# A change to a kernel

A Trainium2 kernel in Tile for eight cores. Each change is traced through the code before it is run; then its result is given, and at the end why.

## The inputs

From the reference program:

~~~python
kernel_name = 'mk_cond_seq_d2_seqx_r2_f1f0e5'
~~~

The reference program's inputs, by name, type and shape, before any split over the cores:

~~~text
x: bfloat16 [4, 1024, 576]
cond_1152: bfloat16 [4, 576]
L0_cond_W_qkv: bfloat16 [576, 1728]
L0_cond_b_qkv: bfloat16 [1728]
L0_cond_W_proj: bfloat16 [576, 576]
L0_cond_b_proj: bfloat16 [576]
L0_cond_W_fc1: bfloat16 [576, 2304]
L0_cond_b_fc1: bfloat16 [2304]
L0_cond_W_fc2: bfloat16 [2304, 576]
L0_cond_b_fc2: bfloat16 [576]
L0_cond_W_ada: bfloat16 [576, 3456]
L0_cond_b_ada: bfloat16 [3456]
L1_cond_P: bfloat16 [576, 64]
L1_cond_W: bfloat16 [2016, 576]
L1_cond_b: bfloat16 [2016]
~~~

## The kernel

This version passes the check below.

~~~python
import numpy as np
import concourse.bass as bass
import concourse.tile as tile
from concourse import mybir
from concourse.kernels.custom_comms.operand import DstId, remote_transfer
from concourse.libnrt import (
    TRN2_NUM_CORES_PER_NODE as NODE,
    PhysicalAddress,
    get_dma_mask_from_physical,
    logical_to_physical_core_id,
)
BF = mybir.dt.bfloat16
F32 = mybir.dt.float32
I32 = mybir.dt.int32
ACT = mybir.ActivationFunctionType
ALU = mybir.AluOpType
AX = mybir.AxisListType
C = 576
H = 16
D = 36
FF = 2304
T = 512
NT = 4
KT = 5
GROUPS = [list(range(8))]
KS = [(k * 128, min(128, C - k * 128)) for k in range(KT)]
def partner_table(node_id_4):
    phys_of = [logical_to_physical_core_id(lg, node_id_4, trn_type="TRN2") for lg in range(NODE)]
    t = {}
    for lg, ps in enumerate(phys_of):
        r = lg % 8
        pd = phys_of[lg - r + (r ^ 1)]
        t[ps] = (pd, get_dma_mask_from_physical(ps, pd))
    return t
PARTNER = [partner_table(0), partner_table(1)]
ALIKE = PARTNER[0] == PARTNER[1]
def partner_of(arm):
    return PARTNER[arm.node_id_4 & 1][arm.pa.phys]
def input_shard_spec():
    return {"x": (("core_a", "core_b"), "hbm", None)}
def kernel(tc, ins, outs):
    nc = tc.nc
    out = outs[0]
    x = ins["x"]
    cond = ins["cond_1152"]
    Wqkv, bqkv = ins["L0_cond_W_qkv"], ins["L0_cond_b_qkv"]
    Wproj, bproj = ins["L0_cond_W_proj"], ins["L0_cond_b_proj"]
    Wfc1, bfc1 = ins["L0_cond_W_fc1"], ins["L0_cond_b_fc1"]
    Wfc2, bfc2 = ins["L0_cond_W_fc2"], ins["L0_cond_b_fc2"]
    Wada, bada = ins["L0_cond_W_ada"], ins["L0_cond_b_ada"]
    P_in, W1, b1 = ins["L1_cond_P"], ins["L1_cond_W"], ins["L1_cond_b"]
    n = 64
    eye = np.eye(128, dtype=np.float32)
    su = np.triu(np.ones((n, n), np.float32), 1)
    consts = np.zeros((128, 128 + 64 * 2), np.float32)
    consts[:, :128] = eye
    consts[:n, 128:192] = su
    consts[:n, 192:256] = su.T
    ctab = nc.inline_tensor(consts, "ctab")
    ii = np.arange(n)
    idx = (ii * (n - 1) - ii * (ii - 1) // 2 - ii).astype(np.int32)[:, None]
    itab = nc.inline_tensor(idx, "itab")
    import contextlib
    es = contextlib.ExitStack()
    with es:
        cst = es.enter_context(tc.sbuf_pool(name="cst", bufs=1))
        wrk = es.enter_context(tc.sbuf_pool(name="wrk", bufs=2))
        psS = es.enter_context(tc.psum_pool(name="psS", bufs=2))
        psO = es.enter_context(tc.psum_pool(name="psO", bufs=2))
        psM = es.enter_context(tc.psum_pool(name="psM", bufs=2))
        def mm(o, l, r, start, stop, **kw):
            nc.tensor.matmul(o, l, r, start=start, stop=stop, **kw)
        pid = nc.sync.partition_id()
        ada = cst.tile([64, 8, 7], F32, name="ada")
        Araw = cst.tile([126, 8, 2], F32, name="Araw")
        QK = cst.tile([128, 2, 8, T], BF, name="QK", tag="big")
        KP = cst.tile([128, 8, T], BF, name="KP")
        QT, KO = QK[:, 0], QK[:, 1]
        VP = cst.tile([128, NT, H, 37], BF, name="VP")
        es_cc = es.enter_context(contextlib.ExitStack())
        cc = es_cc.enter_context(tc.collective(replica_groups=GROUPS, shared_outs=[ada[:], Araw[:], KP[:], VP[:]], sems=8))
        next_sem = iter(cc.sems)
        zeros = {}
        def zt(name, groups):
            t_ = cst.tile([128, groups, 64], F32, name=name)
            nc.gpsimd.memset(t_[:], 0.0)
            return t_
        warm = cst.tile([1, 1], F32, name="warm")
        nc.vector.memset(warm[:], 0.0)
        apid = nc.scalar.partition_id()
        c_sb = cst.tile([4, C], BF, name="c_sb")
        nc.sync.dma_start(out=c_sb[:], in_=cond[:, :])
        x_sb = cst.tile([128, NT, C], BF, name="x_sb")
        xr = x[:, :, :].flatten().rearrange("(t p c) -> p t c", p=128, c=C)
        cf = cst.tile([128, 256], F32, name="cf")
        nc.sync.dma_start(out=cf[:], in_=ctab[:, :])
        for t in range(0, NT, 2):
            nc.sync.dma_start(out=x_sb[:, t:t + 2, :], in_=xr[:, t:t + 2, :])
        Wa = cst.tile([128, KT, 448], BF, name="Wa")
        aoff = nc.s_assert_within(apid * 448 - (apid // 7) * 128, 0, 3008,
                                  skip_runtime_bounds_check_because="the index is in 0..7, so the start is 448 * index or, for index 7, 3008")
        nc.scalar.dma_start(out=Wa[:, 0:4, :], in_=Wada[0:512, bass.ds(aoff, 448)].rearrange("(k p) c -> p k c", p=128))
        nc.scalar.dma_start(out=Wa[0:64, 4, :], in_=Wada[512:576, bass.ds(aoff, 448)])
        nc.scalar.dma_start(out=Wa[64:65, 4, :], in_=bada[:].rearrange("(o c) -> o c", o=1)[:, bass.ds(aoff, 448)])
        P_sb = cst.tile([128, KT, 64], BF, name="P_sb")
        nc.sync.dma_start(out=P_sb[:, 0:4, :], in_=P_in[0:512, :].rearrange("(k p) c -> p k c", p=128))
        nc.sync.dma_start(out=P_sb[0:64, 4, :], in_=P_in[512:576, :])
        def load_w(name, W, b, cols, eng):
            w = cst.tile([128, KT, cols], BF, name=name, tag=name)
            eng.dma_start(out=w[:, 0:4, :], in_=W[0:512, :].rearrange("(k p) c -> p k c", p=128))
            eng.dma_start(out=w[0:64, 4, :], in_=W[512:576, :])
            eng.dma_start(out=w[64:65, 4, :], in_=b[:].rearrange("(o c) -> o c", o=1))
            return w
        Wq = load_w("Wq", Wqkv, bqkv, 3 * C, nc.sync)
        Wv = cst.tile([126, 2, C], BF, name="Wv")
        nc.sync.dma_start(out=Wv[:], in_=W1[bass.ds(pid * 252, 252), :].rearrange("(m p) c -> p m c", p=126))
        WvT = cst.tile([128, KT, 252], BF, name="WvT")
        nc.sync.dma_start(out=WvT[64:65, 4, :], in_=b1[:].rearrange("(o c) -> o c", o=1)[:, bass.ds(pid * 252, 252)])
        idx_sb = cst.tile([64, 1], I32, name="idx_sb")
        nc.sync.dma_start(out=idx_sb[:], in_=itab[:, :])
        Wp = load_w("Wp", Wproj, bproj, C, nc.sync)
        W1s = load_w("W1s", Wfc1, bfc1, FF, nc.sync)
        W2s = cst.tile([128, 18, C], BF, name="W2s")
        nc.sync.dma_start(out=W2s[:], in_=Wfc2[:, :].rearrange("(k p) c -> p k c", p=128))
        b2b = cst.tile([128, C], BF, name="b2b")
        nc.sync.dma_start(out=b2b[:], in_=bfc2[:].partition_broadcast(128))
        idb = cst.tile([128, 128], BF, name="idb")
        nc.vector.tensor_copy(idb[:], cf[:, 0:128])
        idf = cf[0:64, 0:64]
        MU = cf[0:64, 128:192]
        ML = cf[0:64, 192:256]
        nc.scalar.activation(warm[:], warm[:], ACT.Exp)
        psT = psM.tile([128, KT, 4], BF, name="psT", tag="M")
        for k, (k0, kn) in enumerate(KS):
            nc.tensor.transpose(psT[0:kn, k, :], c_sb[:, k0:k0 + kn], idb[0:4, 0:4])
        cT = cst.tile([128, KT, 4], F32, name="cT")
        eT = cst.tile([128, KT, 4], F32, name="eT")
        nc.vector.memset(cT[:, 4, :], 0.0)
        nc.vector.tensor_copy(cT[:, 0:4, :], psT[:, 0:4, :])
        nc.vector.tensor_copy(cT[0:64, 4, :], psT[0:64, 4, :])
        nc.scalar.activation(eT[:], cT[:], ACT.Exp, scale=-1.0)
        nc.vector.tensor_scalar(eT[:], eT[:], 1.0, None, op0=ALU.add)
        nc.vector.reciprocal(eT[:], eT[:])
        sT = cst.tile([128, KT, 4, 2], BF, name="sT")
        for d in range(2):
            nc.vector.tensor_tensor(sT[:, :, :, d], eT[:], cT[:], op=ALU.mult)
        nc.vector.memset(sT[64:65, 4, :, :], 1.0)
        psA = psM.tile([64, 7, 8], F32, name="psA", tag="M")
        for m in range(7):
            for k in range(KT):
                kn = 128 if k < 4 else 65
                mm(psA[:, m, :], Wa[0:kn, k, m * 64:(m + 1) * 64], sT[0:kn, k].rearrange("p a b -> p (a b)"), k == 0, k == KT - 1)
        ada_src = cst.tile([64, 8, 7], F32, name="ada_src")
        nc.vector.tensor_copy(ada_src[:].rearrange("p s m -> p m s"), psA[:])
        rv = next(next_sem)
        inc = cc.remote_dma_broadcast_einops(ada[:], ada_src[:], remote_sem=rv, rearrange="R p S m -> S p R m")
        cc.wait_inc(rv, inc, acquire=[ada[:]])
        adaf = ada[:].rearrange("p r m -> p (r m)")
        mod = cst.tile([128, 6, KT], F32, name="mod")
        for s in range(6):
            for par in range(2):
                nb = 5 - par
                b0 = 9 * s + par
                dst = mod[64 * par:64 * par + 64, s, 0:nb]
                cols = [b if b < 49 else b + 2 for b in range(b0, b0 + 2 * nb, 2)]
                runs = []
                for i, cidx in enumerate(cols):
                    if runs and cidx == runs[-1][1][-1] + 2:
                        runs[-1][1].append(cidx)
                    else:
                        runs.append((i, [cidx]))
                for i0, rr in runs:
                    addc = 1.0 if s in (1, 4) else 0.0
                    nc.vector.tensor_scalar(mod[64 * par:64 * par + 64, s, i0:i0 + len(rr)],
                                            adaf[:, rr[0]:rr[-1] + 1:2], addc, None, op0=ALU.add)
        mhalf = cst.tile([128, 4], F32, name="mhalf")
        nc.gpsimd.memset(mhalf[:], -0.5)
        def norm(srcs, dsts):
            m = len(srcs)
            mv = wrk.tile([128, 4, 2], F32, name="mv")
            for i, src in enumerate(srcs):
                st = wrk.tile([128, 2, 6], F32, name="st", bufs=4)
                for q in range(2):
                    nc.vector.bn_stats(st[:, q, :], src[:, q * 288:(q + 1) * 288])
                nc.vector.bn_aggr(mv[:, i, :], st[:])
            rs = wrk.tile([128, 4], F32, name="rs")
            ve = wrk.tile([128, 4], F32, name="ve")
            nc.vector.tensor_scalar(ve[:, 0:m], mv[:, 0:m, 1], 1e-6, None, op0=ALU.add)
            nc.gpsimd.tensor_tensor(rs[:, 0:m], ve[:, 0:m], mhalf[:, 0:m], op=ALU.pow)
            for i, (src, dst) in enumerate(zip(srcs, dsts)):
                nc.vector.tensor_scalar(dst, src, mv[:, i, 0:1], rs[:, i:i + 1], op0=ALU.subtract, op1=ALU.mult)
        def to_feat(src, dst, sec, tiles, k, use_act):
            k0, kn = KS[k]
            lo, n = tiles[0] * 128, len(tiles) * 128
            ps = psM.tile([128, n], BF, name="psF", tag="M")
            for i, t in enumerate(tiles):
                nc.tensor.transpose(ps[0:kn, i * 128:(i + 1) * 128], src[:, t, k0:k0 + kn], idb[:])
            d = dst[0:kn, k, lo:lo + n]
            if sec is None:
                if use_act:
                    nc.scalar.copy(d, ps[0:kn, :])
                else:
                    nc.vector.tensor_copy(d, ps[0:kn, :])
            elif use_act:
                nc.scalar.activation(d, ps[0:kn, :], ACT.Identity, bias=mod[0:kn, sec, k:k + 1], scale=mod[0:kn, sec + 1, k:k + 1])
            else:
                nc.vector.tensor_scalar(d, ps[0:kn, :], mod[0:kn, sec + 1, k:k + 1], mod[0:kn, sec, k:k + 1], op0=ALU.mult, op1=ALU.add)
        xn = cst.tile([128, NT, C], BF, name="xn", tag="xn")
        for hf in range(2):
            ts = (2 * hf, 2 * hf + 1)
            norm([x_sb[:, t, :] for t in ts], [xn[:, t, :] for t in ts])
        kp = [128, 128, 128, 128, 65]
        sh = {}
        def small(rows=64, cols=64, name="sm", bufs=3):
            return wrk.tile([rows, cols], F32, name=name, bufs=bufs)
        def zt2(name, groups):
            return [zt(name + str(i), groups) for i in range(2)]
        G = zt("G", 2)
        Wcs = zt2("Wc", 3)
        t1 = zt("t1", 1)
        Fl, Fu, Yt = zt("Fl", 2), zt("Fu", 1), zt("Yt", 2)
        P1t = zt("P1t", 2)
        Lts, Ubs = zt2("Lt", 2), zt2("Ub", 2)
        An, Exs, X2s = zt("An", 2), zt2("Ex", 1), zt2("X2", 3)
        def sq(pool_tag, name, groups=1):
            return psM.tile([128, groups, 64], F32, name=name, tag="M")
        def qr_gen():
            psg = psM.tile([64, 64], F32, name="psg", tag="M")
            for k, (k0, kn) in enumerate(KS):
                mm(psg[:], P_sb[0:kn, k, :], P_sb[0:kn, k, :], k == 0, k == KT - 1)
            nc.vector.tensor_copy(G[0:64, 0, :], psg[:])
            dscr = small(name="dscr")
            dia = cst.tile([64, 1], F32, name="dia")
            nc.vector.tensor_tensor(dscr[:], G[0:64, 0, :], idf, op=ALU.mult)
            nc.vector.reduce_sum(dia[:], dscr[:], axis=AX.X)
            nc.vector.tensor_scalar(dia[:], dia[:], 1e-30, None, op0=ALU.max)
            nc.gpsimd.tensor_tensor(dia[:], dia[:], mhalf[0:64, 0:1], op=ALU.pow)
            cur = 0
            for j in range(2):
                nc.vector.tensor_scalar(Wcs[0][0:64, j, :], idf, dia[:, 0:1], None, op0=ALU.mult)
            MLh = cst.tile([64, 64], F32, name="MLh")
            MUh = cst.tile([64, 64], F32, name="MUh")
            idh = cst.tile([64, 64], F32, name="idh")
            nc.vector.tensor_scalar(idh[:], idf, 0.5, None, op0=ALU.mult)
            nc.vector.tensor_tensor(MLh[:], ML, idh[:], op=ALU.add)
            nc.vector.tensor_tensor(MUh[:], MU, idh[:], op=ALU.add)
            yield
            for it in range(5):
                Wc = Wcs[cur]
                ps1 = sq("M", "ps1")
                mm(ps1[:], G[:], Wc[:, 1, :], True, True)
                nc.vector.tensor_copy(t1[0:64, 0, :], ps1[0:64, 0, :])
                yield
                ps2 = sq("M", "ps2")
                mm(ps2[:], Wc[:, 1:3, :], t1[:, 0, :], True, True)
                E = small(name="E")
                nc.vector.tensor_tensor(E[:], ps2[0:64, 0, :], idf, op=ALU.subtract)
                nc.vector.tensor_tensor(Fl[0:64, 0, :], E[:], MLh[:], op=ALU.mult)
                nc.vector.tensor_tensor(Fu[0:64, 0, :], E[:], MUh[:], op=ALU.mult)
                Yp = small(name="Yp")
                nc.vector.tensor_tensor(Yp[:], idf, Fu[0:64, 0, :], op=ALU.subtract)
                yield
                ps3 = sq("M", "ps3")
                mm(ps3[:], Fl[:], Fu[:, 0, :], True, True)
                nc.vector.tensor_tensor(Yt[0:64, 0, :], Yp[:], ps3[0:64, 0, :], op=ALU.add)
                yield
                ps4 = sq("M", "ps4", 2)
                mm(ps4[:, 0, :], Yt[:], Wc[:, 0, :], True, True)
                mm(ps4[:, 1, :], Wc[:, 0:2, :], Yt[:, 0, :], True, True)
                cur ^= 1
                nc.vector.tensor_copy(Wcs[cur][0:64, 0:2, :], ps4[0:64])
                yield
            Wc = Wcs[cur]
            sh["newton"] = True
            P1f = cst.tile([64, 64], F32, name="P1f")
            nc.vector.tensor_copy(P1f[:], P_sb[0:64, 0, :])
            pst = psM.tile([64, 64], F32, name="pst", tag="M")
            nc.tensor.transpose(pst[:], P1f[:], idf)
            nc.vector.tensor_copy(P1t[0:64, 0, :], pst[:])
            yield
            psq = sq("M", "psq", 2)
            mm(psq[:, 0, :], P1t[:], Wc[:, 1, :], True, True)
            mm(psq[:, 1, :], Wc[:, 1:3, :], P1t[:, 0, :], True, True)
            Qq = cst.tile([64, 2, 64], F32, name="Qq")
            nc.vector.tensor_copy(Qq[:], psq[0:64])
            yield
            rec_u = None
            NSW = 10
            for it in range(NSW):
                Lt, Ub = Lts[it % 2], Ubs[it % 2]
                Ln_, Un = Lts[(it + 1) % 2], Ubs[(it + 1) % 2]
                if it == 0:
                    Rz = Qq
                else:
                    Rz = wrk.tile([64, 2, 64], F32, name="Rz")
                    psc = sq("M", "psc", 2)
                    mm(psc[:, 0, :], Lt[:], Ub[:, 0, :], True, True)
                    mm(psc[:, 1, :], Ub[:], Lt[:, 0, :], True, True)
                    nc.vector.tensor_tensor(Rz[:], Qq[:], psc[0:64], op=ALU.subtract)
                yield
                ds = small(name="ds")
                dq = wrk.tile([64, 1], F32, name="dq")
                nc.vector.tensor_tensor(ds[:], Rz[:, 0, :], idf, op=ALU.mult)
                nc.vector.reduce_sum(dq[:], ds[:], axis=AX.X)
                sg = wrk.tile([64, 1], F32, name="sg", bufs=4)
                nc.vector.tensor_scalar(sg[:], dq[:], 0.0, 0.5, op0=ALU.is_ge, op1=ALU.subtract)
                ud = wrk.tile([64, 1], F32, name="ud", bufs=4)
                nc.vector.tensor_scalar(ud[:], sg[:], 2.0, dq[:, 0:1], op0=ALU.mult, op1=ALU.add)
                if it < NSW - 1:
                    tu = small(name="tu")
                    nc.vector.tensor_tensor(tu[:], Rz[:, 0, :], MU, op=ALU.mult)
                    nc.vector.scalar_tensor_tensor(Un[0:64, 0, :], idf, ud[:, 0:1], tu[:], op0=ALU.mult, op1=ALU.add)
                    rec_n = wrk.tile([64, 1], F32, name="rec_u", bufs=3)
                    nc.vector.reciprocal(rec_n[:], ud[:])
                    if rec_u is None:
                        rec_u = rec_n
                    tl = small(name="tl")
                    nc.vector.tensor_tensor(tl[:], Rz[:, 1, :], MU, op=ALU.mult)
                    if it == 0:
                        nc.vector.tensor_scalar(Ln_[0:64, 0, :], tl[:], rec_u[:, 0:1], None, op0=ALU.mult)
                    else:
                        nc.vector.scalar_tensor_tensor(Ln_[0:64, 0, :], tl[:], rec_u[:, 0:1], Lt[0:64, 0, :], op0=ALU.mult, op1=ALU.add)
                    rec_u = rec_n
                    yield
            sgn = cst.tile([64, 1], F32, name="sgn")
            nc.vector.tensor_scalar(sgn[:], sg[:], -2.0, None, op0=ALU.mult)
            Ws = cst.tile([64, 64], F32, name="Ws")
            nc.vector.tensor_scalar(Ws[:], Wc[0:64, 0, :], sgn[:, 0:1], None, op0=ALU.mult)
            psw = psM.tile([64, 64], F32, name="psw", tag="M")
            nc.tensor.transpose(psw[:], Ws[:], idf)
            WsT = cst.tile([64, 64], BF, name="WsT")
            nc.vector.tensor_copy(WsT[:], psw[:])
            yield
            PT = cst.tile([64, C], BF, name="PT")
            ps = psM.tile([64, C], BF, name="psP", tag="M")
            for k, (k0, kn) in enumerate(KS):
                nc.tensor.transpose(ps[:, k0:k0 + kn], P_sb[0:kn, k, :], idb[0:kn, 0:kn])
            nc.vector.tensor_copy(PT[:], ps[:])
            yield
            U = cst.tile([128, KT, 64], BF, name="U")
            ps = psM.tile([128, KT, 64], F32, name="psU", tag="M")
            for k, (k0, kn) in enumerate(KS):
                mm(ps[0:kn, k, :], PT[:, k0:k0 + kn], WsT[:], True, True)
            nc.vector.tensor_copy(U[:, 0:4, :], ps[:, 0:4, :])
            nc.vector.tensor_copy(U[0:64, 4, :], ps[0:64, 4, :])
            sh["U"] = U
            yield
            UT = cst.tile([64, C], BF, name="UT")
            for h in range(2):
                ps = psM.tile([64, 288], F32, name="psUT", tag="M")
                mm(ps[:], WsT[:], PT[:, 288 * h:288 * h + 288], True, True)
                nc.vector.tensor_copy(UT[:, 288 * h:288 * h + 288], ps[:])
                yield
            sh["UT"] = UT
            yield
        def rot_gen():
            for k, (k0, kn) in enumerate(KS):
                ps = psM.tile([128, 252], BF, name="psW", tag="M")
                for m in range(2):
                    nc.tensor.transpose(ps[0:kn, m * 126:m * 126 + 126], Wv[:, m, k0:k0 + kn], idb[0:126, 0:126])
                nc.vector.tensor_copy(WvT[0:kn, k], ps[0:kn])
                yield
            psv = psM.tile([126, 2, 8], F32, name="psv", tag="M")
            for m in range(2):
                for k in range(KT):
                    mm(psv[:, m, :], WvT[0:kp[k], k, m * 126:m * 126 + 126], sT[0:kp[k], k].rearrange("p a b -> p (a b)"), k == 0, k == KT - 1)
            v_src = cst.tile([126, 8, 2], F32, name="v_src")
            nc.vector.tensor_copy(v_src[:].rearrange("p s m -> p m s"), psv[:])
            inc = cc.remote_dma_broadcast_einops(Araw[:], v_src[:], remote_sem=sem_v, rearrange="R p S m -> S p R m")
            cc.wait_inc(sem_v, inc, acquire=[Araw[:]])
            yield
            yield
            yield
            psvt = psM.tile([16, 126], F32, name="psvt", tag="M")
            nc.tensor.transpose(psvt[:], Araw[:].rearrange("p r m -> p (r m)"), cf[0:126, 0:126])
            vt = cst.tile([16, 126], F32, name="vt")
            nc.vector.tensor_copy(vt[:], psvt[:])
            vd = nc.dram_tensor("vd", [2016], F32)
            nc.sync.dma_start(out=vd[:].rearrange("(a b) -> a b", b=126), in_=vt[:])
            Aup = cst.tile([64, 64], F32, name="Aup")
            nc.vector.memset(Aup[:, 0:1], 0.0)
            nc.gpsimd.indirect_dma_start(out=Aup[:, 1:64], out_offset=None, in_=vd[:].rearrange("(n o) -> n o", o=1),
                                         in_offset=bass.IndirectOffsetOnAxis(ap=idx_sb[:, 0:1], axis=0))
            nc.vector.tensor_tensor(Aup[:], Aup[:], MU, op=ALU.mult)
            for _ in range(6):
                yield
            psa = psM.tile([64, 64], F32, name="psa", tag="M")
            nc.tensor.transpose(psa[:], Aup[:], idf)
            SQ = 6
            DEG = 8
            Ad = small(name="Ad")
            nc.vector.tensor_tensor(Ad[:], psa[:], Aup[:], op=ALU.subtract)
            nc.vector.tensor_scalar(An[0:64, 0, :], Ad[:], 2.0 ** -SQ, None, op0=ALU.mult)
            nc.vector.scalar_tensor_tensor(Exs[0][0:64, 0, :], An[0:64, 0, :], -1.0 / DEG, idf, op0=ALU.mult, op1=ALU.add)
            cur = 0
            yield
            for d in range(DEG - 1, 0, -1):
                ps = sq("M", "pse")
                mm(ps[:], An[:], Exs[cur][:, 0, :], True, True)
                cur ^= 1
                nc.vector.scalar_tensor_tensor(Exs[cur][0:64, 0, :], ps[0:64, 0, :], 1.0 / d, idf, op0=ALU.mult, op1=ALU.add)
                yield
            E = Exs[cur]
            ps = psM.tile([64, 64], F32, name="pset", tag="M")
            nc.tensor.transpose(ps[:], E[0:64, 0, :], idf)
            nc.vector.tensor_copy(X2s[0][0:64, 0, :], E[0:64, 0, :])
            nc.vector.tensor_copy(X2s[0][0:64, 1, :], ps[:])
            yield
            for s in range(SQ):
                X2, Xn = X2s[s % 2], X2s[(s + 1) % 2]
                ps = sq("M", "psx", 2)
                mm(ps[:, 0, :], X2[:, 1:3, :], X2[:, 0, :], True, True)
                mm(ps[:, 1, :], X2[:, 0:2, :], X2[:, 1, :], True, True)
                nc.vector.tensor_copy(Xn[0:64, 0:2, :], ps[0:64])
                yield
            X2 = X2s[SQ % 2]
            while "UT" not in sh:
                yield
            RmT = cst.tile([64, 64], BF, name="RmT")
            nc.vector.tensor_tensor(RmT[:], X2[0:64, 1, :], idf, op=ALU.subtract)
            Mr = cst.tile([64, C], BF, name="Mr")
            for h in range(2):
                ps = psM.tile([64, 288], F32, name="psMr", tag="M")
                mm(ps[:], RmT[:], sh["UT"][:, 288 * h:288 * h + 288], True, True)
                nc.vector.tensor_copy(Mr[:, 288 * h:288 * h + 288], ps[:])
                yield
            sh["Mr"] = Mr
        def gate_gen():
            gb = cst.tile([128, 2, C], BF, name="gb")
            ones = cst.tile([128, 128], BF, name="ones")
            nc.vector.memset(ones[:], 1.0)
            for gi, sec in enumerate((2, 5)):
                for k, (k0, kn) in enumerate(KS):
                    dg = wrk.tile([128, 128], BF, name="dg")
                    nc.vector.tensor_scalar(dg[0:kn, 0:kn], idb[0:kn, 0:kn], mod[0:kn, sec, k:k + 1], None, op0=ALU.mult)
                    ps = psM.tile([128, 128], F32, name="psG", tag="M")
                    mm(ps[:, 0:kn], ones[0:kn, :], dg[0:kn, 0:kn], True, True)
                    nc.vector.tensor_copy(gb[:, gi, k0:k0 + kn], ps[:, 0:kn])
                    yield
            for k in range(KT):
                nc.gpsimd.tensor_tensor(Wp[0:kp[k], k, :], Wp[0:kp[k], k, :], gb[0:kp[k], 0, :], op=ALU.mult)
            for k in range(18):
                nc.gpsimd.tensor_tensor(W2s[:, k, :], W2s[:, k, :], gb[:, 1, :], op=ALU.mult)
                yield
            nc.gpsimd.tensor_tensor(b2b[:], b2b[:], gb[:, 1, :], op=ALU.mult)
            yield
        hT = cst.tile([128, KT, T], BF, name="hT", tag="hT")
        VO = cst.tile([128, NT, H, 37], BF, name="VO")
        O_sb = cst.tile([128, NT, C], BF, name="O_sb")
        OT = cst.tile([128, KT, T], BF, name="OT")
        x1b = cst.tile([128, NT, C], F32, name="x1b")
        xn2 = xn
        nc.gpsimd.memset(VO[:, :, :, 36:37], 1.0)
        nc.gpsimd.memset(hT[64:65, 4, :], 1.0)
        nc.gpsimd.memset(OT[64:65, 4, :], 1.0)
        sem_v = next(next_sem)
        g_qr, g_rot, g_gate = qr_gen(), rot_gen(), gate_gen()
        while "newton" not in sh:
            next(g_qr)
        for k in range(KT):
            to_feat(xn, hT, 0, range(NT), k, k % 2 == 1)
        def qk(p, which):
            dst, base = ((QT, 0), (KO, C))[which]
            ps = psM.tile([128, T], F32, name="psQ", tag="M")
            for k in range(KT):
                for h in range(2):
                    c0 = base + (2 * p + h) * D
                    mm(ps[64 * h:64 * h + 64, :], Wq[0:kp[k], k, c0:c0 + 64], hT[0:kp[k], k, :], k == 0, k == KT - 1)
            nc.vector.tensor_copy(dst[:, p, :], ps[:])
        def vproj(t):
            for h in range(2):
                ps = psM.tile([128, 288], F32, name="psV", tag="M")
                for k in range(KT):
                    mm(ps[:], hT[0:kp[k], k, t * 128:(t + 1) * 128], Wq[0:kp[k], k, 2 * C + 288 * h:2 * C + 288 * h + 288],
                       k == 0, k == KT - 1)
                nc.vector.tensor_copy(VO[:, t, 8 * h:8 * h + 8, 0:36], ps[:].rearrange("p (a d) -> p a d", d=D))
        def exchange(pairs):
            rv = next(next_sem)
            for arm in tc.SwitchCoreId([mybir.EngineType.Pool], n=NODE if ALIKE else 4 * NODE):
                dst, mask = partner_of(arm)
                pa = PhysicalAddress.from_phys(dst)
                engines = [e for e in range(16) if mask >> e & 1]
                share = len(engines) // len(pairs)
                sends = []
                for n_, (d, s) in enumerate(pairs):
                    m = sum(1 << e for e in engines[n_ * share:(n_ + 1) * share])
                    sends.append(remote_transfer(dst_ids=[DstId(rid=pa.rid, pnc=pa.pnc)], dma_engine_mask=m,
                                                 remote_sem=rv.sem, src=s, dst=d))
                cc.remote_dma_fused(sends)
            cc.wait_inc(rv, share * len(pairs), acquire=[d for d, _ in pairs])
        oacc = {}
        def unit(p, hf, own, kt2):
            if (p, hf) not in oacc:
                oacc[p, hf] = psO.tile([128, 2, 2, 37], F32, name="psOa", tag="O")
            oa = oacc[p, hf]
            Ks, Vs = (KO, VO) if own else (KP, VP)
            S = psS.tile([128, 2, 2, 256], F32, name="psS", tag="S")
            for j in range(2):
                kt = 2 * kt2 + j
                for h in range(2):
                    mm(S[:, h, j, :], Ks[64 * h:64 * h + D, p, kt * 128:(kt + 1) * 128], QT[64 * h:64 * h + D, p, hf * 256:hf * 256 + 256],
                       j == 0, True, skip_group_check=True)
            Pt = wrk.tile([128, 2, 2, 256], BF, name="Pt", bufs=4)
            nc.scalar.activation(Pt[:], S[:], ACT.Exp, scale=float(D) ** -0.5)
            for j in range(2):
                for h in range(2):
                    for q in range(2):
                        first = own and kt2 == 0 and j == 0 and h == 0 and q == 0
                        last = (not own) and kt2 == 1 and j == 1 and h == 1 and q == 1
                        mm(oa[:, q, h, :], Pt[:, h, j, q * 128:(q + 1) * 128], Vs[:, 2 * kt2 + j, 2 * p + h, :], first, last, skip_group_check=True)
            if not own and kt2 == 1:
                rec = wrk.tile([128, 2, 2, 1], F32, name="rec")
                nc.vector.reciprocal(rec[:], oa[:, :, :, 36:37])
                nc.vector.tensor_tensor(O_sb[:, 2 * hf:2 * hf + 2, 72 * p:72 * p + 72].rearrange("p q (h d) -> p q h d", h=2), oa[:, :, :, 0:36],
                                        rec[:].broadcast_to([128, 2, 2, 36]), op=ALU.mult)
        def post(hf, act):
            ts = (2 * hf, 2 * hf + 1)
            for k in range(KT):
                to_feat(O_sb, OT, None, ts, k, act and k % 2 == 1)
                yield
            x1s = []
            for t in ts:
                x1 = wrk.tile([128, C], F32, name="x1", bufs=3)
                for h in range(2):
                    ps = psM.tile([128, 288], F32, name="psPr", tag="M")
                    for k in range(KT):
                        mm(ps[:], OT[0:kp[k], k, t * 128:(t + 1) * 128], Wp[0:kp[k], k, 288 * h:288 * h + 288], k == 0, k == KT - 1)
                    nc.vector.tensor_tensor(x1[:, 288 * h:288 * h + 288], ps[:], x_sb[:, t, 288 * h:288 * h + 288], op=ALU.add)
                    yield
                x1s.append(x1)
            norm([x1[:] for x1 in x1s], [xn2[:, t, :] for t in ts])
            for t, x1 in zip(ts, x1s):
                nc.gpsimd.tensor_tensor(x1b[:, t, :], x1[:], b2b[:], op=ALU.add)
            yield
            for k in range(KT):
                to_feat(xn2, h2T, 3, ts, k, act and k % 2 == 1)
                yield
        def step(g, n=1):
            for _ in range(n):
                next(g, None)
        def drain(g):
            for _ in g:
                pass
        def vo_flat(v):
            return v[:].rearrange("p t h d -> p (t h d)")
        def kx(a, b):
            return KP[:, a:b, :].rearrange("p a t -> p (a t)"), KO[:, a:b, :].rearrange("p a t -> p (a t)")
        qk(0, 0)
        qk(0, 1)
        for kt2 in range(2):
            vproj(2 * kt2)
            vproj(2 * kt2 + 1)
            unit(0, 0, True, kt2)
        exchange([kx(0, 1), (vo_flat(VP), vo_flat(VO))])
        qk(1, 0)
        qk(1, 1)
        exchange([kx(1, 2)])
        todo = [(p, w) for p in range(2, 8) for w in range(2)]
        units = []
        units += [(1, 0, True, 0), (1, 0, True, 1)]
        units += [(0, 0, False, 0), (0, 0, False, 1), (1, 0, False, 0), (1, 0, False, 1)]
        for p in range(2, 8):
            units += [(p, 0, o, j) for o in (True, False) for j in range(2)]
        done = 2
        for i, u in enumerate(units):
            unit(*u)
            if todo and u[0] < 8:
                p, w = todo.pop(0)
                qk(p, w)
                if w == 1 and p in (3, 5, 7):
                    exchange([kx(p - 1, p + 1)])
            else:
                step(g_qr)
            step(g_rot)
            step(g_gate)
        h2T = cst.tile([128, KT, T], BF, name="h2T", tag="hT")
        nc.gpsimd.memset(h2T[64:65, 4, :], 1.0)
        g_post = post(0, False)
        n = 0
        for p in range(8):
            for o in (True, False):
                for j in range(2):
                    unit(p, 1, o, j)
                    step(g_qr)
                    step(g_rot)
                    step(g_gate)
                    n += 1
                    if n > 3:
                        step(g_post)
        for g in (g_qr, g_rot, g_gate, g_post):
            drain(g)
        es_cc.close()
        U, Mr = sh["U"], sh["Mr"]
        gT = cst.tile([128, 18, T], BF, name="gT", tag="big")
        evs = [cst.tile([128, 2, 8, C], BF, name="ev0", tag="Wq"), cst.tile([128, 2, 8, C], BF, name="ev1", tag="W1s")]
        cc = es.enter_context(tc.collective(replica_groups=GROUPS, shared_outs=[e[:] for e in evs], sems=4))
        next_sem = iter(cc.sems)
        def fc1(hf, g):
            for m0 in range(0, 18, 4):
                nm = min(4, 18 - m0)
                ps = psS.tile([128, 4, 256], F32, name="psF1", tag="S")
                for j in range(nm):
                    m = m0 + j
                    for k in range(KT):
                        mm(ps[:, j, :], W1s[0:kp[k], k, m * 128:(m + 1) * 128], h2T[0:kp[k], k, hf * 256:hf * 256 + 256], k == 0 and j % 2 == 0, k == KT - 1,
                           skip_group_check=True)
                    step(g)
                nc.scalar.activation(gT[:, m0:m0 + nm, hf * 256:hf * 256 + 256], ps[:, 0:nm, :], ACT.Gelu_apprx_tanh)
        def fc2(t):
            ps = psS.tile([128, 2, 512], F32, name="psF2", tag="S")
            for h in range(2):
                for k in range(18):
                    mm(ps[:, h, 0:288], gT[:, k, t * 128:(t + 1) * 128], W2s[:, k, 288 * h:288 * h + 288], k == 0, k == 17)
            return ps
        def finish(t, ps):
            x2 = wrk.tile([128, C], F32, name="x2")
            nc.vector.tensor_tensor(x2[:].rearrange("p (h c) -> p h c", h=2), ps[:, :, 0:288],
                                    x1b[:, t, :].rearrange("p (h c) -> p h c", h=2), op=ALU.add)
            x2h = wrk.tile([128, C], BF, name="x2h")
            nc.vector.tensor_copy(x2h[:], x2[:])
            yield
            pst2 = psM.tile([128, KT, 128], BF, name="pst2", tag="M")
            for k, (k0, kn) in enumerate(KS):
                nc.tensor.transpose(pst2[0:kn, k, :], x2h[:, k0:k0 + kn], idb[:])
            x2T = wrk.tile([128, KT, 128], BF, name="x2T")
            nc.vector.tensor_copy(x2T[:, 0:4, :], pst2[:, 0:4, :])
            nc.scalar.copy(x2T[0:64, 4, :], pst2[0:64, 4, :])
            yield
            psz = psO.tile([64, 128], F32, name="psz", tag="O")
            for k, (k0, kn) in enumerate(KS):
                mm(psz[:], U[0:kn, k, :], x2T[0:kn, k, :], k == 0, k == KT - 1)
            zT = wrk.tile([64, 128], BF, name="zT")
            nc.vector.tensor_copy(zT[:], psz[:])
            yield
            psr = [psM.tile([128, 288], F32, name="psR", tag="M") for _ in range(2)]
            for h in range(2):
                mm(psr[h][:], zT[:], Mr[:, 288 * h:288 * h + 288], True, True)
            fin = wrk.tile([128, C], BF, name="fin")
            for h in range(2):
                nc.vector.tensor_tensor(fin[:, 288 * h:288 * h + 288], psr[h][:], x2[:, 288 * h:288 * h + 288], op=ALU.add)
            every = evs[t // 2][:, t % 2]
            rv = next(next_sem)
            inc = cc.remote_dma_broadcast_einops(every, fin[:], remote_sem=rv, repeat="R p c -> S p R c")
            cc.wait_inc(rv, inc, acquire=[every])
            ov = out[:, :, :].flatten().rearrange("(r t p c) -> t p r c", r=8, t=NT, p=128)
            nc.sync.dma_start(out=ov[t], in_=every)
        g1 = post(1, True)
        fc1(0, g1)
        drain(g1)
        a0 = fc2(0)
        a1 = fc2(1)
        f0 = finish(0, a0)
        f1 = finish(1, a1)
        def both():
            for g in (f0, f1):
                for _ in g:
                    yield
                yield
        gb_ = both()
        fc1(1, gb_)
        drain(gb_)
        a2 = fc2(2)
        f2 = finish(2, a2)
        a3 = fc2(3)
        drain(f2)
        drain(finish(3, a3))
~~~

## The check

Each version is built for the chip and then run in the instruction-level simulator with its race detector on. The run must end, and the outputs must be finite and agree with the reference within bounds. A version can fail by a data race, a semaphore race, a deadlock, NaN or inf, wrong values, a read of memory that it has not written, or a refusal by the build. The simulator fills memory that was never written with NaN and refuses most reads of bytes that still belong to an earlier tile. Tile gives a tile its slot at its first write; tiles of one tag take their slots in the order in which the code first writes them, while other ready work may be reordered; a deadlock over slots is found when the kernel is built.

## Change 1, to the kernel above

~~~diff
--- before.py
+++ after.py
@@ -66,7 +66,8 @@
         cst = es.enter_context(tc.sbuf_pool(name="cst", bufs=1))
         wrk = es.enter_context(tc.sbuf_pool(name="wrk", bufs=2))
         psS = es.enter_context(tc.psum_pool(name="psS", bufs=2))
-        psO = es.enter_context(tc.psum_pool(name="psO", bufs=2))
+        psO = es.enter_context(tc.psum_pool(name="psO", bufs=1))
+        psC = es.enter_context(tc.psum_pool(name="psC", bufs=1))
         psM = es.enter_context(tc.psum_pool(name="psM", bufs=2))
         def mm(o, l, r, start, stop, **kw):
             nc.tensor.matmul(o, l, r, start=start, stop=stop, **kw)
@@ -94,36 +95,52 @@
         xr = x[:, :, :].flatten().rearrange("(t p c) -> p t c", p=128, c=C)
         cf = cst.tile([128, 256], F32, name="cf")
         nc.sync.dma_start(out=cf[:], in_=ctab[:, :])
-        for t in range(0, NT, 2):
-            nc.sync.dma_start(out=x_sb[:, t:t + 2, :], in_=xr[:, t:t + 2, :])
         Wa = cst.tile([128, KT, 448], BF, name="Wa")
         aoff = nc.s_assert_within(apid * 448 - (apid // 7) * 128, 0, 3008,
                                   skip_runtime_bounds_check_because="the index is in 0..7, so the start is 448 * index or, for index 7, 3008")
         nc.scalar.dma_start(out=Wa[:, 0:4, :], in_=Wada[0:512, bass.ds(aoff, 448)].rearrange("(k p) c -> p k c", p=128))
         nc.scalar.dma_start(out=Wa[0:64, 4, :], in_=Wada[512:576, bass.ds(aoff, 448)])
         nc.scalar.dma_start(out=Wa[64:65, 4, :], in_=bada[:].rearrange("(o c) -> o c", o=1)[:, bass.ds(aoff, 448)])
+        for t in range(0, NT):
+            nc.sync.dma_start(out=x_sb[:, t, :], in_=xr[:, t, :])
+        def load_w(name, W, b, cols, eng, step=4):
+            w = cst.tile([128, KT, cols], BF, name=name, tag=name)
+            load_into(w, W, b, eng, step)
+            return w
+        def load_into(w, W, b, eng, step):
+            for k in range(0, 4, step):
+                eng.dma_start(out=w[:, k:k + step, :], in_=W[128 * k:128 * (k + step), :].rearrange("(k p) c -> p k c", p=128))
+            eng.dma_start(out=w[0:64, 4, :], in_=W[512:576, :])
+            eng.dma_start(out=w[64:65, 4, :], in_=b[:].rearrange("(o c) -> o c", o=1))
+        Wq = load_w("Wq", Wqkv, bqkv, 3 * C, nc.sync, 1)
         P_sb = cst.tile([128, KT, 64], BF, name="P_sb")
         nc.sync.dma_start(out=P_sb[:, 0:4, :], in_=P_in[0:512, :].rearrange("(k p) c -> p k c", p=128))
         nc.sync.dma_start(out=P_sb[0:64, 4, :], in_=P_in[512:576, :])
-        def load_w(name, W, b, cols, eng):
-            w = cst.tile([128, KT, cols], BF, name=name, tag=name)
-            eng.dma_start(out=w[:, 0:4, :], in_=W[0:512, :].rearrange("(k p) c -> p k c", p=128))
-            eng.dma_start(out=w[0:64, 4, :], in_=W[512:576, :])
-            eng.dma_start(out=w[64:65, 4, :], in_=b[:].rearrange("(o c) -> o c", o=1))
-            return w
-        Wq = load_w("Wq", Wqkv, bqkv, 3 * C, nc.sync)
         Wv = cst.tile([126, 2, C], BF, name="Wv")
         nc.sync.dma_start(out=Wv[:], in_=W1[bass.ds(pid * 252, 252), :].rearrange("(m p) c -> p m c", p=126))
         WvT = cst.tile([128, KT, 252], BF, name="WvT")
         nc.sync.dma_start(out=WvT[64:65, 4, :], in_=b1[:].rearrange("(o c) -> o c", o=1)[:, bass.ds(pid * 252, 252)])
         idx_sb = cst.tile([64, 1], I32, name="idx_sb")
         nc.sync.dma_start(out=idx_sb[:], in_=itab[:, :])
-        Wp = load_w("Wp", Wproj, bproj, C, nc.sync)
-        W1s = load_w("W1s", Wfc1, bfc1, FF, nc.sync)
+        Wp = cst.tile([128, KT, C], BF, name="Wp")
+        W1s = cst.tile([128, KT, FF], BF, name="W1s", tag="W1s")
         W2s = cst.tile([128, 18, C], BF, name="W2s")
-        nc.sync.dma_start(out=W2s[:], in_=Wfc2[:, :].rearrange("(k p) c -> p k c", p=128))
         b2b = cst.tile([128, C], BF, name="b2b")
-        nc.sync.dma_start(out=b2b[:], in_=bfc2[:].partition_broadcast(128))
+        def load_late(src):
+            nc.vector.tensor_copy(Wp[:, :, 0:1], src.broadcast_to([128, KT, 1]))
+            load_into(Wp, Wproj, bproj, nc.sync, 4)
+        def load_late1(src, lo, hi):
+            nc.vector.tensor_copy(W1s[:, lo:hi, 0:1], src.broadcast_to([128, hi - lo, 1]))
+            for k in range(lo, min(hi, 4)):
+                nc.sync.dma_start(out=W1s[:, k, :], in_=Wfc1[128 * k:128 * (k + 1), :])
+            if hi == 5:
+                nc.sync.dma_start(out=W1s[0:64, 4, :], in_=Wfc1[512:576, :])
+                nc.sync.dma_start(out=W1s[64:65, 4, :], in_=bfc1[:].rearrange("(o c) -> o c", o=1))
+        def load_late2(src, lo, hi):
+            nc.vector.tensor_copy(W2s[:, lo:hi, 0:1], src.broadcast_to([128, hi - lo, 1]))
+            nc.sync.dma_start(out=W2s[:, lo:hi, :], in_=Wfc2[128 * lo:128 * hi, :].rearrange("(k p) c -> p k c", p=128))
+            if lo == 0:
+                nc.sync.dma_start(out=b2b[:], in_=bfc2[:].partition_broadcast(128))
         idb = cst.tile([128, 128], BF, name="idb")
         nc.vector.tensor_copy(idb[:], cf[:, 0:128])
         idf = cf[0:64, 0:64]
@@ -145,13 +162,15 @@
         for d in range(2):
             nc.vector.tensor_tensor(sT[:, :, :, d], eT[:], cT[:], op=ALU.mult)
         nc.vector.memset(sT[64:65, 4, :, :], 1.0)
-        psA = psM.tile([64, 7, 8], F32, name="psA", tag="M")
-        for m in range(7):
+        psA = psM.tile([128, 4, 8], F32, name="psA", tag="M")
+        for m in range(4):
+            w = min(128, 448 - 128 * m)
             for k in range(KT):
                 kn = 128 if k < 4 else 65
-                mm(psA[:, m, :], Wa[0:kn, k, m * 64:(m + 1) * 64], sT[0:kn, k].rearrange("p a b -> p (a b)"), k == 0, k == KT - 1)
+                mm(psA[0:w, m, :], Wa[0:kn, k, m * 128:m * 128 + w], sT[0:kn, k].rearrange("p a b -> p (a b)"), k == 0, k == KT - 1)
         ada_src = cst.tile([64, 8, 7], F32, name="ada_src")
-        nc.vector.tensor_copy(ada_src[:].rearrange("p s m -> p m s"), psA[:])
+        for par in range(2):
+            nc.vector.tensor_copy(ada_src[:, :, par:7:2].rearrange("p s m -> p m s"), psA[64 * par:64 * par + 64, 0:4 - par, :])
         rv = next(next_sem)
         inc = cc.remote_dma_broadcast_einops(ada[:], ada_src[:], remote_sem=rv, rearrange="R p S m -> S p R m")
         cc.wait_inc(rv, inc, acquire=[ada[:]])
@@ -223,9 +242,9 @@
         Lts, Ubs = zt2("Lt", 2), zt2("Ub", 2)
         An, Exs, X2s = zt("An", 2), zt2("Ex", 1), zt2("X2", 3)
         def sq(pool_tag, name, groups=1):
-            return psM.tile([128, groups, 64], F32, name=name, tag="M")
+            return psC.tile([128, groups, 64], F32, name=name, tag="C")
         def qr_gen():
-            psg = psM.tile([64, 64], F32, name="psg", tag="M")
+            psg = psC.tile([64, 64], F32, name="psg", tag="C")
             for k, (k0, kn) in enumerate(KS):
                 mm(psg[:], P_sb[0:kn, k, :], P_sb[0:kn, k, :], k == 0, k == KT - 1)
             nc.vector.tensor_copy(G[0:64, 0, :], psg[:])
@@ -274,7 +293,7 @@
             sh["newton"] = True
             P1f = cst.tile([64, 64], F32, name="P1f")
             nc.vector.tensor_copy(P1f[:], P_sb[0:64, 0, :])
-            pst = psM.tile([64, 64], F32, name="pst", tag="M")
+            pst = psC.tile([64, 64], F32, name="pst", tag="C")
             nc.tensor.transpose(pst[:], P1f[:], idf)
             nc.vector.tensor_copy(P1t[0:64, 0, :], pst[:])
             yield
@@ -326,19 +345,19 @@
             nc.vector.tensor_scalar(sgn[:], sg[:], -2.0, None, op0=ALU.mult)
             Ws = cst.tile([64, 64], F32, name="Ws")
             nc.vector.tensor_scalar(Ws[:], Wc[0:64, 0, :], sgn[:, 0:1], None, op0=ALU.mult)
-            psw = psM.tile([64, 64], F32, name="psw", tag="M")
+            psw = psC.tile([64, 64], F32, name="psw", tag="C")
             nc.tensor.transpose(psw[:], Ws[:], idf)
             WsT = cst.tile([64, 64], BF, name="WsT")
             nc.vector.tensor_copy(WsT[:], psw[:])
             yield
             PT = cst.tile([64, C], BF, name="PT")
-            ps = psM.tile([64, C], BF, name="psP", tag="M")
+            ps = psC.tile([64, C], BF, name="psP", tag="C")
             for k, (k0, kn) in enumerate(KS):
                 nc.tensor.transpose(ps[:, k0:k0 + kn], P_sb[0:kn, k, :], idb[0:kn, 0:kn])
             nc.vector.tensor_copy(PT[:], ps[:])
             yield
             U = cst.tile([128, KT, 64], BF, name="U")
-            ps = psM.tile([128, KT, 64], F32, name="psU", tag="M")
+            ps = psC.tile([128, KT, 64], F32, name="psU", tag="C")
             for k, (k0, kn) in enumerate(KS):
                 mm(ps[0:kn, k, :], PT[:, k0:k0 + kn], WsT[:], True, True)
             nc.vector.tensor_copy(U[:, 0:4, :], ps[:, 0:4, :])
@@ -347,7 +366,7 @@
             yield
             UT = cst.tile([64, C], BF, name="UT")
             for h in range(2):
-                ps = psM.tile([64, 288], F32, name="psUT", tag="M")
+                ps = psC.tile([64, 288], F32, name="psUT", tag="C")
                 mm(ps[:], WsT[:], PT[:, 288 * h:288 * h + 288], True, True)
                 nc.vector.tensor_copy(UT[:, 288 * h:288 * h + 288], ps[:])
                 yield
@@ -355,12 +374,12 @@
             yield
         def rot_gen():
             for k, (k0, kn) in enumerate(KS):
-                ps = psM.tile([128, 252], BF, name="psW", tag="M")
+                ps = psC.tile([128, 252], BF, name="psW", tag="C")
                 for m in range(2):
                     nc.tensor.transpose(ps[0:kn, m * 126:m * 126 + 126], Wv[:, m, k0:k0 + kn], idb[0:126, 0:126])
                 nc.vector.tensor_copy(WvT[0:kn, k], ps[0:kn])
                 yield
-            psv = psM.tile([126, 2, 8], F32, name="psv", tag="M")
+            psv = psC.tile([126, 2, 8], F32, name="psv", tag="C")
             for m in range(2):
                 for k in range(KT):
                     mm(psv[:, m, :], WvT[0:kp[k], k, m * 126:m * 126 + 126], sT[0:kp[k], k].rearrange("p a b -> p (a b)"), k == 0, k == KT - 1)
@@ -371,7 +390,7 @@
             yield
             yield
             yield
-            psvt = psM.tile([16, 126], F32, name="psvt", tag="M")
+            psvt = psC.tile([16, 126], F32, name="psvt", tag="C")
             nc.tensor.transpose(psvt[:], Araw[:].rearrange("p r m -> p (r m)"), cf[0:126, 0:126])
             vt = cst.tile([16, 126], F32, name="vt")
             nc.vector.tensor_copy(vt[:], psvt[:])
@@ -384,7 +403,7 @@
             nc.vector.tensor_tensor(Aup[:], Aup[:], MU, op=ALU.mult)
             for _ in range(6):
                 yield
-            psa = psM.tile([64, 64], F32, name="psa", tag="M")
+            psa = psC.tile([64, 64], F32, name="psa", tag="C")
             nc.tensor.transpose(psa[:], Aup[:], idf)
             SQ = 6
             DEG = 8
@@ -401,7 +420,7 @@
                 nc.vector.scalar_tensor_tensor(Exs[cur][0:64, 0, :], ps[0:64, 0, :], 1.0 / d, idf, op0=ALU.mult, op1=ALU.add)
                 yield
             E = Exs[cur]
-            ps = psM.tile([64, 64], F32, name="pset", tag="M")
+            ps = psC.tile([64, 64], F32, name="pset", tag="C")
             nc.tensor.transpose(ps[:], E[0:64, 0, :], idf)
             nc.vector.tensor_copy(X2s[0][0:64, 0, :], E[0:64, 0, :])
             nc.vector.tensor_copy(X2s[0][0:64, 1, :], ps[:])
@@ -420,7 +439,7 @@
             nc.vector.tensor_tensor(RmT[:], X2[0:64, 1, :], idf, op=ALU.subtract)
             Mr = cst.tile([64, C], BF, name="Mr")
             for h in range(2):
-                ps = psM.tile([64, 288], F32, name="psMr", tag="M")
+                ps = psC.tile([64, 288], F32, name="psMr", tag="C")
                 mm(ps[:], RmT[:], sh["UT"][:, 288 * h:288 * h + 288], True, True)
                 nc.vector.tensor_copy(Mr[:, 288 * h:288 * h + 288], ps[:])
                 yield
@@ -455,18 +474,21 @@
         nc.gpsimd.memset(OT[64:65, 4, :], 1.0)
         sem_v = next(next_sem)
         g_qr, g_rot, g_gate = qr_gen(), rot_gen(), gate_gen()
-        while "newton" not in sh:
-            next(g_qr)
         for k in range(KT):
             to_feat(xn, hT, 0, range(NT), k, k % 2 == 1)
-        def qk(p, which):
-            dst, base = ((QT, 0), (KO, C))[which]
+        def qk(m):
             ps = psM.tile([128, T], F32, name="psQ", tag="M")
             for k in range(KT):
-                for h in range(2):
-                    c0 = base + (2 * p + h) * D
-                    mm(ps[64 * h:64 * h + 64, :], Wq[0:kp[k], k, c0:c0 + 64], hT[0:kp[k], k, :], k == 0, k == KT - 1)
-            nc.vector.tensor_copy(dst[:, p, :], ps[:])
+                mm(ps[:], Wq[0:kp[k], k, 128 * m:128 * m + 128], hT[0:kp[k], k, :], k == 0, k == KT - 1)
+            st = wrk.tile([128, T], BF, name="qst", bufs=3)
+            nc.vector.tensor_copy(st[:], ps[:])
+            f = 128 * m
+            while f < 128 * m + 128:
+                which, h = f // C, (f % C) // D
+                e = min(which * C + (h + 1) * D, 128 * m + 128)
+                row = 64 * (h % 2) + (f % C) - h * D
+                nc.sync.dma_start(out=QK[row:row + e - f, which, h // 2, :], in_=st[f - 128 * m:e - 128 * m, :])
+                f = e
         def vproj(t):
             for h in range(2):
                 ps = psM.tile([128, 288], F32, name="psV", tag="M")
@@ -545,34 +567,31 @@
             return v[:].rearrange("p t h d -> p (t h d)")
         def kx(a, b):
             return KP[:, a:b, :].rearrange("p a t -> p (a t)"), KO[:, a:b, :].rearrange("p a t -> p (a t)")
-        qk(0, 0)
-        qk(0, 1)
-        for kt2 in range(2):
-            vproj(2 * kt2)
-            vproj(2 * kt2 + 1)
-            unit(0, 0, True, kt2)
-        exchange([kx(0, 1), (vo_flat(VP), vo_flat(VO))])
-        qk(1, 0)
-        qk(1, 1)
-        exchange([kx(1, 2)])
-        todo = [(p, w) for p in range(2, 8) for w in range(2)]
-        units = []
-        units += [(1, 0, True, 0), (1, 0, True, 1)]
+        for m in (0, 4, 5, 1):
+            qk(m)
+        for t in range(4):
+            vproj(t)
+        exchange([kx(0, 2), (vo_flat(VP), vo_flat(VO))])
+        events = {1: [(qk, 6)], 2: [(qk, 2)], 3: [(exchange, [kx(2, 4)])], 5: [(qk, 7)], 7: [(qk, 3)], 8: [(exchange, [kx(4, 6)])],
+                  9: [(qk, 8)], 11: [(exchange, [kx(6, 8)])]}
+        events.setdefault(4, []).append((load_late, KP[:, 1:2, 0:1]))
+        events.setdefault(6, []).append((load_late1, KP[:, 1:2, 0:1], 0, 5))
+        events.setdefault(10, []).append((load_late2, KP[:, 3:4, 0:1], 0, 6))
+        events.setdefault(15, []).append((load_late2, KP[:, 5:6, 0:1], 6, 12))
+        events.setdefault(20, []).append((load_late2, KP[:, 7:8, 0:1], 12, 18))
+        units = [(0, 0, True, 0), (0, 0, True, 1), (1, 0, True, 0), (1, 0, True, 1)]
         units += [(0, 0, False, 0), (0, 0, False, 1), (1, 0, False, 0), (1, 0, False, 1)]
-        for p in range(2, 8):
+        units = [(0, 0, True, 0), (0, 0, True, 1), (0, 0, False, 0), (0, 0, False, 1)]
+        for p in range(1, 8):
             units += [(p, 0, o, j) for o in (True, False) for j in range(2)]
-        done = 2
         for i, u in enumerate(units):
             unit(*u)
-            if todo and u[0] < 8:
-                p, w = todo.pop(0)
-                qk(p, w)
-                if w == 1 and p in (3, 5, 7):
-                    exchange([kx(p - 1, p + 1)])
-            else:
-                step(g_qr)
+            for f_, *a_ in events.get(i, []):
+                f_(*a_)
+            step(g_qr)
             step(g_rot)
-            step(g_gate)
+            if i > 8:
+                step(g_gate)
         h2T = cst.tile([128, KT, T], BF, name="h2T", tag="hT")
         nc.gpsimd.memset(h2T[64:65, 4, :], 1.0)
         g_post = post(0, False)
~~~

### Trace

1. The diff in order.
 - PSUM pools: `psO` goes from 2 to 1 buffer; new `psC` has 1.
 - Loads: `x_sb` is loaded per tile, `Wq` per k and earlier. `Wp`, `W1s`, `W2s`, `b2b` move into `load_late*`, each led by a vector copy from `KP`.
 - `psA` becomes `[128, 4, 8]`, with two copies into `ada_src`.
 - The `qr_gen` and `rot_gen` PSUM tiles move from tag "M" to tag "C".
 - The Newton pre-run loop goes.
 - `qk(m)` computes 128 dense columns, stages them in `qst`, and scatters to `QK` by DMA.
 - The main loop becomes an event table with four exchanges; `g_gate` starts at i = 9.

2. PSUM banks. `psS` has 2 tiles of 4096 bytes, so 4 banks; `psO` 1, `psC` 1, `psM` 2. The total is 8 of 8, which fits.

3. Does one `psO` slot deadlock? `oacc[p, hf]` is held from the first own unit to the reciprocal and multiply at `not own and kt2 == 1`. The second assignment to `units` replaces the interleaved list, so p = 0 takes i = 0..3, p = 1 takes 4..7, p = 7 takes 28..31. Each accumulator is read out before the next first write. The hf = 1 loop is sequential too. `psz` comes later and is copied at once. Closed.

4. Does one `psC` slot deadlock between two generators? Each tile is read before the `yield` that follows it: `ps1` into `t1`, `ps2` into `E`, `ps4` into `Wcs[cur]`, `psW` into `WvT`, `psa` into `Ad`, `pset` into `X2s[0]`. None is live across a yield. `psvt` waits on `Araw`, whose senders need only `psv`, which precedes it on every core. No cycle.

5. `psA`: m = 0..2 write 128 rows, m = 3 writes w = 64. The copies read rows 0:64 of m = 0..3 into s-columns 0, 2, 4, 6, and rows 64:128 of m = 0..2 into 1, 3, 5. Old block index 2m + par matches. Unwritten rows 64:128 of m = 3 are not read. Each group finishes before the next `start`, so clearing the bank's written-bits harms nothing.

6. Scatter indices in `qk`. m = 0: f = 0..36 to row 0 of pair 0, 36..72 to row 64, 72..108 to row 0 of pair 1, 108..128 to row 64 (20 rows). m = 1 continues at f = 128: h = 3, row = 64 + 128 - 108 = 84, 16 rows. m = 4: f = 512, h = 14, row 8, 28 rows; 540..576 is head 15; 576 starts K head 0. m = 8 ends at 1152. Every head gets rows 0..35 or 64..99, in the right place.

7. Availability. `(0, 4, 5, 1)` gives K columns 0..191 (heads 0..4 whole) and Q columns 0..255, enough for `kx(0, 2)`. Event 1's m = 6 reaches K column 319, so `kx(2, 4)` at 3 has heads 4..7. Event 5's m = 7 reaches 447, so `kx(4, 6)` at 8 has heads 8..11. m = 8 at 9 precedes `kx(6, 8)` at 11. Q: p = 3 at i = 12 needs columns to 287 (m = 2, event 2); p = 5 at 20 needs to 431 (m = 3, event 7). Partner reads at i = 10, 18 and 26 follow their exchanges. Closed for the live rows.

8. Semaphores: `ada`, `sem_v`, four exchanges, six of `sems=8`. With two pairs, `share * len(pairs)` still counts the engines used. No semaphore serves two exchanges.

9. Late loads. `Wp` is loaded at event 4. `g_gate` first steps at i = 9, so its 11th step, with the first `Wp` and `W2s[:, 0]` use, is i = 19. `W2s` 0:6 arrives at 10, 6:12 at 15 (first use i = 25), 12:18 at 20 (first use i = 31). `b2b` comes with lo = 0. The writes precede their readers in code; Tile tracks the copy-then-DMA overlap. The copied column is overwritten wherever read; rows 65..127 of k = 4 are outside `kp`.

10. SBUF: `qst` adds 3 × 1024 bytes. Adding up `cst` gives about 170208 (including "big" 18432, "Wq" 18432, W1s 23040, W2s 20736, x1b 9216, the zero tiles 8704). `wrk` gives about 35232 + 3072. The total is 208512 against about 208 KiB = 212992 by the Trainium skill's SBUF page. It fits by roughly 4.4 KB.

11. Who writes the other rows of `QK`? The removed `qk` computed `c0:c0 + 64`, 64 columns per head, and `tensor_copy(dst[:, p, :], ps[:])` wrote all 128 rows. The new scatter writes only 36 of every 64 rows (step 6). No memset of `QK`, `QT` or `KO` is in the code. So rows 36..63 and 100..127 have no writer.

12. Who reads them? `unit` slices `64 * h:64 * h + D`, 36 rows, so the attention matmuls avoid them. But `kx` returns `KO[:, a:b, :]`, all 128 partitions, as the `src` of `remote_transfer`. At the first `exchange([kx(0, 2), ...])` the DMA reads 56 partitions × 2 × 512 elements never written. They are NaN in the simulator and, if sent, would land in the same rows of the partner's `KP`.

13. Is that closed downstream? `load_late(KP[:, 1:2, 0:1])` copies all 128 partitions on the vector engine. Once sent, rows 36..63 and 100..127 would therefore enter `Wp[:, :, 0:1]` before the DMA overwrites the live part. `load_late1` and `load_late2` do the same for `W1s` and `W2s`. The final outputs would not be touched, since every live element is rewritten. Yet the read of unwritten bytes happens, on every core and every schedule.

14. Weighing: the slots, indices, semaphores and order hold. The fault met first is the exchange's full-partition read of `KO`, whose pad rows lost their writer; it is certain on every schedule. The staging copies take the same rows of `KP`. The doubt is whether the check objects to a transfer whose pad values never reach a result. The forecast is a refusal for reading memory never written, at the first exchange.

Verdict before the run: it reads memory that it has not written, or goes out of bounds (chance of passing: 30 in 100).

### Result

The version read memory that it had not written, or went out of bounds.

~~~text
concourse.bass_interp.WorkerFailure: Worker process crashed during simulation: 1 (exit code 1), 2 (exit code 1), 3 (exit code 1), 4 (exit code 1), 5 (exit code 1), 6 (exit code 1), 7 (exit code 1), 8 (exit code 1)
Worker 1 raised RuntimeError: Attempt to read data for sbuf tensor QK_116 (id: 8) accessed memory that's partially uninitialized
(The other workers' errors are in this exception's `raised`, and on stderr.)
~~~

## Trying a fix

Steps 11 and 12 already found it. The message names `QK_116`, the tile `QK` whose half `QK[:, 1]` is `KO`; `exchange([kx(0, 2), ...])` sends all 128 partitions of `KO`, pad rows 36..63 and 100..127 included. One full write of `KO` before the scatter supplies them, for every `kx` call.

~~~diff
--- before.py
+++ after.py
@@ -470,4 +470,5 @@
         x1b = cst.tile([128, NT, C], F32, name="x1b")
         xn2 = xn
+        nc.gpsimd.memset(KO[:, :, :], 0.0)
         nc.gpsimd.memset(VO[:, :, :, 36:37], 1.0)
         nc.gpsimd.memset(hT[64:65, 4, :], 1.0)
~~~

The memset stands before the first `qk`, so Tile makes every scatter DMA into `KO` wait for it, and live rows keep their values. Pad rows are then zero in `KO`, in the partner's `KP` and in the `load_late` copies. Pads of `QT` are never read. No tile, slot or semaphore is added. What remains is a second fault hidden so far, such as a race or wrong values; the indices and the order of events recount well. Chance of passing: 84 in 100.

The patched version passed the check.

The run confirms that the read error is gone and that none of the check's faults remains; the patched version was not run on a chip. The patch removes the refused read by giving the sent pad rows a writer. By the code no result depends on those rows, so it only quiets the check: the outputs would be the same without it. It gives up a little freedom: K scatters wait for a Pool write that also covers live rows, which they rewrite. Pads still cross to the partner; narrowing `kx` and the `load_late*` copies would be another place to mend.

## Why change 1 failed

The deciding rule comes from the check: most reads of SBUF bytes never written stop the run, this send's among them, whether or not a result uses them. Before the change `nc.vector.tensor_copy(dst[:, p, :], ps[:])` filled both 64-row halves of each pair, pads included, so a send of all partitions was safe.

On a chip the pad rows would carry leftover bytes into unused rows of `KP` and, through the copies, into weight elements that are either rewritten by the loads or lie outside `kp`. By the code no result uses them, so only the checker objects (not run).

The trace in hindsight. The forecast was right. Steps 11 and 12 decided it. Two descriptions in the trace are false, and neither bears on the verdict. Step 1 says "an event table with four exchanges": the table holds three, at 3, 8 and 11, and the first exchange stands before the loop. Step 5 says "s-columns": the slice `par:7:2` is on the m axis of `ada_src`, so these are m-columns. The result settles step 14's doubt: a read of unused pad rows is refused. The patched version passed, which agrees with the weighing that slots, indices, semaphores and order hold.

To carry over. When a full-partition write is replaced by a scatter that fills only the live rows, list every reader of the tile, transfers to other cores included, and check that none still takes the whole partition range without a writer for the rest.
